# A change to a kernel

A Trainium2 kernel in raw Bass. Each change is traced through the code before it is run; then its result is given, and at the end why.

## The inputs

From the reference program:

~~~python
kernel_name = 'mk_cond_resid_d4_seqx_r8_717b29'
~~~

The reference program's inputs, by name, type and shape:

~~~text
x: float32 [32, 32, 512]
itok_B_0_15: int32 [32]
itok_B_0_2: int32 [32]
itok_B_3_7: int32 [32]
itok_Bx16_0_63: int32 [32, 16]
itok_B_207_1644: int32 [32]
L0_cond_weights: float32 [16, 32, 32]
L1_cond_W: float32 [512, 512]
L1_cond_lora_A: float32 [5, 512, 32]
L1_cond_lora_B_w: float32 [512, 32]
L2_cond_weight: float32 [8, 512, 512]
L3_cond_Wq: float32 [4096, 512]
L3_cond_Wk: float32 [1024, 512]
L3_cond_Wv: float32 [1024, 512]
L3_cond_Wo: float32 [512, 4096]
L3_cond_q_norm_w: float32 [128]
L3_cond_k_norm_w: float32 [128]
L3_cond_k_cache: float32 [64, 32, 8, 128]
L3_cond_v_cache: float32 [64, 32, 8, 128]
~~~

## The kernel

This version passes the check below. Parts that the changes do not touch are left out, as marked.

~~~python
from contextlib import ExitStack
import concourse.bass as bass
import numpy as np
from concourse import mybir
F32 = mybir.dt.float32
F32R = mybir.dt.float32r
I32 = mybir.dt.int32
ALU = mybir.AluOpType
ACT = mybir.ActivationFunctionType
AX_X = mybir.AxisListType.X
P = 128
BANK = 512
B, S, H = 32, 32, 512
TOK = B * S
TT = TOK // P
BT = P // S
KC = H // P
# ... lines 18 to 20 left out
NE = 8
D, HQ, HK = 128, 32, 8
REP = HQ // HK
QW = REP * D
WE = QW + 2 * D
QK = QW + D
PAGES, PS, NPP = 64, 32, 16
L = NPP * PS
KEYS = L + S
NCH = L // P
# ... lines 31 to 37 stand in the diff
HALF = D // 2
MASKED = 1e30
# ... lines 40 to 42 left out
IN_RANGE = "the block table holds numbers of pages"
PI_IN = float(np.nextafter(np.float32(np.pi), np.float32(0.0)))
def f32(ap):
    return ap.bitcast(F32)
# ... lines 47 to 54 stand in the diff
        return self.ctx.enter_context(self.nc.semaphore(f"{self.prefix}_{name}"))
def three_pass(pe, out, w_hi, w_lo, x_hi, x_lo, first, last):
# ... lines 57 to 63 stand in the diff
        w0 = room[:, 3 * TT * P:].rearrange("p (t c) -> p t c", t=TT)
        low_t = room[:, 0:TT * P].rearrange("p (t c) -> p t c", t=TT)
        bw_t = room[:, TT * P:TT * P + H]
        idx = m.sb("idx", [1, 2, B], I32)
# ... lines 68 to 73 left out
        bw_n = m.sb("bw_n", [R, H])
        lab_i = m.sb("lab_i", [P, B], I32)
        lab = m.sb("lab", [P, TT])
# ... lines 77 to 83 stand in the diff
        picked = [[w2a[:, r, b] for b in range(BT)] for r in range(2)]
        picked.append([x[:, i * H:(i + 1) * H] for x in spare for i in range(2)])
# ... lines 86 to 166 left out
        def load_w0(eng, engine, part):
            eng.wait_ge(idx_in, 32)
            eng.wait_ge(w0_zero, 1)
            tiles = W0_TILES[part]
            for b, s in enumerate(states(engine, tiles), tiles[0] * BT):
                t, r = b // BT, slice((b % BT) * S, (b % BT + 1) * S)
                eng.dma_start(w0[r, t, r], inp["L0_cond_weights"][bass.ds(s, 1)].rearrange("a c d -> (a c) d")).then_inc(w0_in[part], 16)
        with nc.Block() as block:
            @block.sync
            def _(sp):
# ... lines 177 to 187 left out
                for e in range(NE):
                    sp.dma_start(w2t[:, e], inp["w2_t"][e].rearrange("(k p) o -> p k o", p=P)).then_inc(w2_in, 16)
# ... lines 190 to 195 left out
                sp.dma_start(len_i[:], inp["itok_B_207_1644"].partition_broadcast(P)).then_inc(rope_in, 16)
                for t in range(TT):
                    sp.wait_ge(x_new, 2 * TT + t + 1)
                    sp.dma_start(x3_d[t], x[:, t, :]).then_inc(x3_out, 16)
                sp.wait_ge(x3_out, 16 * TT)
                sp.wait_ge(w_in, 16)
            @block.gpsimd
            def _(pool):
                g = nc.gpsimd
                g.memset(w0, 0.0).then_inc(w0_zero, 1)
                g.memset(ident[:], 0.0).then_inc(ident_made, 1)
# ... lines 207 to 219 left out
                def table(i, half, values, weights):
# ... lines 221 to 228 left out
            def _(pe):
                def end(u, ins):
# ... lines 231 to 284 left out
            def _(act):
                load_w0(act, mybir.EngineType.Activation, 0)
                def pick(g):
# ... lines 288 to 290 left out
                    for b in BY_ACT[k]:
                        act.activation(picked[g % SLOTS][b], adapter_rows(t, b, k, adapter), ACT.Copy).then_inc(picked_act, 1)
                for i, u in enumerate(uses):
# ... lines 294 to 298 left out
                    if u in split_no:
# ... lines 300 to 302 left out
                        act.activation(xT_hi[:, :, j * P:(j + 1) * P], bank[:].rearrange("p (k t) -> p k t", k=KC),
                                       ACT.Copy).then_inc(split_hi, 1)
                    elif kind == "low" and j < KC:
                        if j == 0:
                            act.wait_ge(w1_in, 16)
                        act.activation(w1_hi[:, j, :], w1n[:, j, :], ACT.Copy).then_inc(w1_hi_done, 1)
                    elif kind == "L1" and j == TT - 3:
                        adapter = adapters(mybir.EngineType.Activation)
                        act.wait_ge(w2_in, 16 * NE)
                        for g in range(SLOTS):
                            pick(g)
                    elif kind == "x2T":
# ... lines 315 to 319 left out
                        act.activation(x2t[j % 2], bank[:].rearrange("p (k t) -> p k t", k=KC), ACT.Copy).then_inc(x2_turned, 1)
# ... lines 321 to 324 left out
            def _(dve):
# ... lines 326 to 375 left out
                for i, u in enumerate(uses):
# ... lines 377 to 385 left out
                    if u == ("L1", TT - 1):
                        adapter = adapters(mybir.EngineType.DVE)
                        dve.wait_ge(w2_in, 16 * NE)
# ... lines 389 to 426 left out
def pages_of(nc, table, b, first, count, engine):
    return nc.values_load_multi_w_load_instructions(table[0:1, bass.ds(b * NPP + first, count)], engines=[engine],
                                                    min_val=0, max_val=PAGES - 1,
                                                    skip_runtime_bounds_check_because=IN_RANGE)[1]
def load_new_keys(eng, q_d, k_d, b, q, tile, sem):
# ... lines 432 to 440 stand in the diff
    eng.dma_start(tile[r, j // PPT, :], v_pages[bass.ds(page, 1)].rearrange("a s c -> (a s) c")).then_inc(sem, 16)
# ... lines 442 to 457 stand in the diff
        power = m.sb("power", [P, REP + 1])
        floor = m.sb("floor", [P, REP + 1])
        qst = [m.sb(f"qst{i}", [P, BT, ST]) for i in range(2)]
        vst = [m.sb(f"vst{i}", [P, D]) for i in range(4)]
        ps = [m.psum(f"ps{i}", [P, 2 * BANK]) for i in range(2)]
        pt = m.psum("pt", [P, 2 * BANK])
        w_in = [w_in0, m.sem("w_in1")]
# ... lines 465 to 475 left out
        turned = m.sem("turned")
# ... lines 477 to 481 left out
        UNROLL = 2 * TT
# ... lines 483 to 492 left out
        with nc.Block() as block:
            @block.sync
            def _(sp):
                sp.sem_inc(stage_free, 2)
                load_head(sp, inp, 1, wn[1][:], w_in[1])
                sp.dma_start(table[:], inp["itok_Bx16_0_63"].rearrange("(a b) j -> a (b j)", a=1)).then_inc(ids_in, 16)
                sp.wait_ge(ids_in, 16)
                def body(it, j, tail):
                    n, c, t, slot = it * UNROLL + j, it * 2 + j // TT, j % TT, j // TT
# ... lines 502 to 513 left out
                    sp.dma_start(v_d[tile, bass.ds(c, 1), :, :].rearrange("b a s d -> (b a) s d"), vst[j % 4][:]).then_inc(stored, 16)
                    if last_head:
                        for i in VALUES_IN[t]:
                            load_value_page(sp, inp, vc0, i, pages0[i], v_in0)
                        for i in KEYS_IN[t]:
                            load_key_page(sp, inp, kT0, i, pages0[i], kq_in0)
                    sp.wait_ge(stored, (n + 1) * 48)
# ... lines 521 to 527 stand in the diff
            @block.tensor
            def _(pe):
                def multiply(j):
                    t, slot = j % TT, j // TT % 2
# ... lines 532 to 540 left out
                def body(it, j, tail):
                    n, c, t, slot = it * UNROLL + j, it * 2 + j // TT, j % TT, j // TT
# ... lines 543 to 550 left out
                    for h in range(REP + 1):
                        o = pt[:, h * P:(h + 1) * P]
                        last = pe.transpose(o, qn[j % 2][:, h * P:(h + 1) * P], ident[:])
                    last.then_inc(turned, 1)
                loop(pe, body)
# ... lines 556 to 561 stand in the diff
                def squares(j, n):
                    act.wait_ge(mm_done, n + 1)
                    if not isinstance(n, int) or n >= 2:
                        act.wait_ge(reduced, n - 1)
                    act.activation(sq[j % 2][:, 0:QW], ps[j % 2][:, 0:QW], ACT.Square).then_inc(q_squared, 1)
                    act.wait_ge(k_roped, n + 1)
                    act.activation(sq[j % 2][:, QW:QK], ps[j % 2][:, QW:QK], ACT.Square).then_inc(squared, 1)
                    if not isinstance(n, int) or n >= 4:
                        act.wait_ge(stage_free, n - 1)
                    act.activation(vst[j % 4][:], ps[j % 2][:, QK:WE], ACT.Copy).then_inc(v_staged, 1)
                squares(0, 0)
                squares(1, 1)
                def body(it, j, tail):
                    n, c, t, slot = it * UNROLL + j, it * 2 + j // TT, j % TT, j // TT
                    if split_at(t, tail and slot == 1):
                        if t == 0:
                            act.wait_ge(w_in[1 - slot], (it + 1 + slot) * 16)
                        k = SPLIT_AT[t]
                        act.activation(wt_hi[1 - slot][:, k, :], wn[1 - slot][:, k, :], ACT.Copy).then_inc(w_hi_done, 1)
                    if not (tail and j >= UNROLL - 2):
                        squares(j + 2, n + 2)
                    act.wait_ge(turned, n + 1)
# ... lines 584 to 587 left out
                    act.activation(qst[j % 2][:, :, QS:ST], k_src, ACT.Copy).then_inc(q_staged, 1)
                loop(act, body)
            @block.vector
            def _(dve):
# ... lines 592 to 598 left out
                def rope(j, n):
# ... lines 600 to 610 left out
                    v.tensor_tensor(tb[s][:, QW + HALF:QK], k[:, lo], sn_k[:, t, hi], ALU.mult).then_inc(k_roped, 1)
# ... lines 612 to 616 left out
                    v.tensor_reduce(ss[s][:], sq[s][:].rearrange("p (h d) -> p h d", h=REP + 1), AX_X, ALU.add).then_inc(reduced, 1)
                rope(0, 0)
                rope(1, 1)
                def body(it, j, tail):
                    n, c, t, slot = it * UNROLL + j, it * 2 + j // TT, j % TT, j // TT
# ... lines 622 to 628 left out
            def _(pool):
                g = nc.gpsimd
                g.memset(power[:], -0.5)
                g.memset(floor[:], D * EPS).then_inc(pool_step, 1)
                pool.wait_ge(pool_step, 1)
                def body(it, j, tail):
                    n, s = it * UNROLL + j, j % 2
                    pool.wait_ge(roped, n + 1)
                    g.tensor_tensor(ta[s][:], ta[s][:], tb[s][:], ALU.add).then_inc(pool_step, 1)
# ... lines 638 to 645 left out
                    g.tensor_tensor(rows(qn), rows(ta), r, ALU.mult).then_inc(normed, 1)
                loop(pool, body)
SL = 8
# ... lines 649 to 660 stand in the diff
        KA, KB = PA * PS, (PG - PA) * PS
        PAD = 2 * KA
        kT = [kT0, m.sb("kT1", [P, PG, HK, PS])]
        k_hi = [m.sb(f"k_hi{i}", [P, PG, PS], F32R) for i in range(SPLITS)]
# ... lines 665 to 667 left out
        vc = [vc0, m.sb("vc1", [P, NCH, HK * D])]
        q = [q0, m.sb("q1", [P, HK, QS])]
        vd = [m.sb(f"vd{i}", [P, HK // GROUP, D]) for i in range(2)]
# ... lines 671 to 686 stand in the diff
        lens_ready = m.sem("lens_ready")
        kq_in = [kq_in0, m.sem("kq_in1")]
        v_in = [v_in0, m.sem("v_in1")]
        k_hi_done = m.sem("k_hi_done")
# ... lines 691 to 697 stand in the diff
        may_reduce = m.sem("may_reduce")
        scored = m.sem("scored")
# ... lines 700 to 702 left out
        turned = m.sem("turned")
        new_turned = m.sem("new_turned")
# ... lines 705 to 710 left out
        gathered = m.sem("gathered")
        valued = m.sem("valued")
        o_staged = m.sem("o_staged")
        o_stored = [m.sem(f"o_stored{i}") for i in range(2)]
# ... lines 715 to 718 left out
            return (j // GROUP * (GROUP + 1) + GROUP) % 2
        def load_keys(eng, b, slot, pages):
# ... lines 721 to 744 stand in the diff
                        if not tail:
# ... lines 746 to 757 stand in the diff
                for half in range(2):
# ... lines 759 to 767 stand in the diff
                g.iota(key_no[:, 0:L], pattern=[[1, L]], base=0, channel_multiplier=0,
# ... lines 769 to 795 stand in the diff
                for j in range(UNROLL):
                    body(B // 2 - 1, j, False, True)
            @block.tensor
            def _(pe):
                def scores(j, n, group):
                    i, x = j % 2, j % SPLITS
                    qh, ql = (a[j // GROUP % 2][:, j % GROUP, :] for a in (q_hi, q_lo))
                    if j % GROUP == 0:
                        pe.wait_ge(q_split, (group + 1) * GROUP)
                    pe.wait_ge(k_split, n + 1)
                    three_pass(pe, ps[i][:, 0, 0:KA], qh, ql, k_hi[x][:, 0:PA, :], k_lo[x][:, 0:PA, :], True, True)
# ... lines 807 to 818 stand in the diff
                    pe.transpose(bank[:, P:2 * P], inv[:, half * P:(half + 1) * P], ident[:]).then_inc(inv_turned, 1)
                def values(j, n):
                    s, h = j // HK % 2, j % HK
                    cols = slice(h * D, (h + 1) * D)
# ... lines 823 to 826 left out
                def new_values(j, group):
                    s, g = j // HK % 2, j // GROUP % 2
                    pe.wait_ge(new_kept, group + 1)
                    pe.matmul(po[g][:], vd[s][:, g, :], pnT[g][:].rearrange("p h q -> p (h q)"), start=False,
                              stop=True).then_inc(valued, GROUP)
# ... lines 832 to 839 left out
                def body(it, j, tail):
                    n = it * UNROLL + j
                    b = it * 2 + j // HK
                    group = it * (UNROLL // GROUP) + j // GROUP
                    late = tail and j + 2 >= UNROLL
# ... lines 845 to 852 stand in the diff
                        scores(j + AHEAD, n + AHEAD, group + 1)
                    if j % GROUP == GROUP - 2:
# ... lines 855 to 860 left out
                    if not late:
# ... lines 862 to 865 left out
                        elif x % GROUP == 1:
                            pe.wait_ge(new_kept, group + 1)
# ... lines 868 to 873 left out
                for j in range(UNROLL):
                    body(B // 2 - 1, j, True)
# ... lines 876 to 888 stand in the diff
                    v.tensor_scalar(mask[slot][:], key_no[:], lens[:, bass.ds(b, 1)], MASKED, ALU.is_ge, ALU.mult).then_inc(masked, 1)
                def q_part(g, it):
                    s, h = g * GROUP // HK % 2, g * GROUP % HK
                    return q[s][:, h:h + GROUP, :], q_hi[g % 2], q_lo[g % 2]
                def split_q_hi(g, it, group):
# ... lines 894 to 900 stand in the diff
                    dve.wait_ge(q_hi_done, group + 1)
                    src, hi, lo = q_part(g, it)
                    v.tensor_tensor(lo[:], src, f32(hi[:]), ALU.subtract).then_inc(q_split, GROUP)
                def minimum(j, n, b):
# ... lines 905 to 917 stand in the diff
                    v.reciprocal(inv[:, bass.ds(b * HK, HK)], total[s][:]).then_inc(inverted, 1)
                def keep(j, n):
                    dve.wait_ge(turned, n + 1)
# ... lines 921 to 930 left out
                minimum(1, 1, 0)
# ... lines 932 to 940 stand in the diff
                        keep(j + 1, n + 1)
                    if not (tail and g >= UNROLL // GROUP):
                        if j % GROUP == 0:
# ... lines 944 to 956 stand in the diff
                for j in range(UNROLL):
                    body(B // 2 - 1, j, True)
# ... lines 959 to 973 stand in the diff
                    for h in range(GROUP):
                        r = slice(h * S, (h + 1) * S)
                        a = act.activation(pnT[j // GROUP % 2][r, h, :], pt[new_bank_of(j)][r, 0:P], ACT.Copy)
                    a.then_inc(new_kept, 1)
                def keep_inv(half, j):
                    act.wait_ge(inv_turned, half + 1)
                    act.activation(invT[:, half, :], pt[new_bank_of(j)][:, P:2 * P], ACT.Copy).then_inc(inv_kept, 1)
                def split_k(j, n, it):
# ... lines 982 to 1022 stand in the diff
    UNROLL = 2 * Q
    CS = CH // SL
# ... lines 1025 to 1030 stand in the diff
        o_hi = [m.sb(f"o_hi{i}", [P, CQ, P], F32R) for i in range(2)]
        o_lo = [m.sb(f"o_lo{i}", [P, CQ, P], F32R) for i in range(2)]
        inv = [room_b[:, i * BT * CQ * S:(i + 1) * BT * CQ * S].rearrange("p (b x) -> p b x", b=BT) for i in range(2)]
        x3, y = ([room[:, (2 * a + i) * H:(2 * a + i + 1) * H] for i in range(2)] for a in range(2))
        py = [m.psum(f"py{i}", [P, BANK]) for i in range(2)]
# ... lines 1036 to 1046 left out
        with nc.Block() as block:
            @block.sync
            def _(sp):
                def load_o(it, i):
# ... lines 1051 to 1053 left out
                    scale = inv_d[bass.ds(t * BT, BT), q * CQ * S:(q + 1) * CQ * S]
                    sp.dma_start(inv[s], scale.partition_broadcast(P)).then_inc(inv_in[s], 16)
                    if q == 0:
# ... lines 1057 to 1062 stand in the diff
                    load_wo(sp, inp, s, wn[s % 2], w_in[s % 2])
                    if s == 3:
                        load_o(0, 1)
                def store(t, s):
                    sp.wait_ge(summed, t + 1)
                    sp.dma_start(out_d[bass.ds(t, 1)].rearrange("a p h -> (a p) h"), y[s]).then_inc(stored[s], 16)
# ... lines 1069 to 1088 left out
            def _(pe):
# ... lines 1090 to 1107 left out
            def _(act):
                def split_w(q):
                    for c in range(q * CQ, (q + 1) * CQ, WG):
                        s = c // CS
                        act.wait_ge(w_in[s % 2], 16 * (s // 2 + 1))
                        act.activation(wt_hi[:, c:c + WG, :], wn[s % 2][:, c % CS:c % CS + WG, :], ACT.Copy).then_inc(w_hi, 1)
                def body(it, i):
# ... lines 1115 to 1120 left out
                    act.activation(dst, src, ACT.Copy).then_inc(o_hi_done, 1)
# ... lines 1122 to 1129 left out
            def _(pool):
# ... lines 1131 to 1140 left out
            def _(dve):
# ... lines 1142 to 1175 left out
def program(nc, inp, out):
    x3_d = nc.dram_tensor("x3_scratch", [TT, P, H], F32).ap()
    q_d = nc.dram_tensor("q_scratch", [B, HK, D, QS], F32).ap()
    k_d = nc.dram_tensor("k_scratch", [B, D, HK * S], F32).ap()
    v_d = nc.dram_tensor("v_scratch", [B, HK, S, D], F32).ap()
    o_d = nc.dram_tensor("o_scratch", [B, D, HK * P], F32).ap()
    inv_d = nc.dram_tensor("inv_scratch", [B * HK, P], F32).ap()
    with ExitStack() as ctx:
        m = Bench(nc, ctx, "all")
        ident = m.sb("ident", [P, P])
        room_a = m.sb("room_a", [P, PG * HK * PS])
# ... lines 1187 to 1209 stand in the diff
          "L3_cond_Wo", "L3_cond_q_norm_w", "L3_cond_k_norm_w", "L3_cond_k_cache", "L3_cond_v_cache"]
def inverse_frequencies():
    return (np.float32(1.0) / np.power(np.float32(THETA), np.arange(0, D, 2, dtype=np.float32) / np.float32(D))).astype(np.float32)
def laid_out(inputs):
    a = {n: np.asarray(inputs[n]) for n in INPUTS}
    heads = lambda n: a[n].reshape(HK, -1, H)
    rows = np.concatenate([heads("L3_cond_Wq"), heads("L3_cond_Wk"), heads("L3_cond_Wv")], axis=1)
    for n in ("L3_cond_Wq", "L3_cond_Wk", "L3_cond_Wv"):
# ... lines 1218 to 1224 stand in the diff
    a["w2_t"] = a.pop("L2_cond_weight").transpose(0, 2, 1)
    a["rope_inv_freq"] = inverse_frequencies()
# ... lines 1227 to 1238 left out
~~~

## The check

Each version is built for the chip and then run in the instruction-level simulator with its race detector on. The run must end, and the outputs must be finite and agree with the reference within bounds. A version can fail by a data race, a semaphore race, a deadlock, NaN or inf, wrong values, a read of memory that it has not written, or a refusal by the build. The simulator fills memory that was never written with NaN and refuses most reads of bytes that still belong to an earlier tile.

## Change 1, to the kernel above

~~~diff
--- before.py
+++ after.py
@@ -31,7 +31,8 @@
 PPT = P // PS
 QS = REP * S
 PG = NPP + 1
-POOL_PAGES = 6
+EARLY_PAGES = 44
+COPIES = {"dve": range(0, 6), "act": range(6, 11), "pool": range(11, 16)}
 ST = QS + S
 THETA, EPS = 10000.0, 1e-6
 SCALE = float(1.0 / np.sqrt(D))
@@ -47,8 +48,8 @@
 class Bench:
     def __init__(self, nc, ctx, prefix):
         self.nc, self.ctx, self.prefix = nc, ctx, prefix
-    def sb(self, name, shape, dt=F32):
-        return self.ctx.enter_context(self.nc.sbuf_tensor(f"{self.prefix}_{name}", shape, dt))
+    def sb(self, name, shape, dt=F32, side=None):
+        return self.ctx.enter_context(self.nc.sbuf_tensor(f"{self.prefix}_{name}", shape, dt, side=side))
     def psum(self, name, shape):
         return self.ctx.enter_context(self.nc.psum_tensor(f"{self.prefix}_{name}", shape, F32))
     def sem(self, name):
@@ -57,7 +58,7 @@
     pe.matmul(out, w_lo, x_hi, start=first, stop=False)
     pe.matmul(out, w_hi, x_lo, start=False, stop=False)
     return pe.matmul(out, w_hi, x_hi, start=False, stop=last)
-def stage_layers(nc, inp, ident, xT_hi, xT_lo, tabs, len_i, x, spare_a, spare_b, wn0, w_in, x3_d):
+def stage_layers(nc, inp, ident, xT_hi, xT_lo, tabs, len_i, x, spare_a, spare_b, w2t, wn0, w_in, x3_d):
     with ExitStack() as ctx:
         m = Bench(nc, ctx, "lay")
         room = tabs[:].rearrange("p a t d -> p (a t d)")
@@ -77,7 +78,6 @@
         lab_of = m.sb("lab_of", [P, LR])
         low_own = [m.sb(f"low_own{i}", [P, LR]) for i in range(2)]
         low = m.sb("low", [P, TT, P])
-        w2t = m.sb("w2t", [P, NE, KC, H])
         SLOTS = 3
         w2a = m.sb("w2a", [P, 2, BT, H])
         spare = spare_a[:, 0:2 * H], spare_b[:, 0:2 * H]
@@ -432,9 +432,10 @@
     eng.dma_start(q[:], q_d[bass.ds(b, 1)].rearrange("a h d x -> d (a h) x")).then_inc(sem, 16)
     eng.dma_start(tile[:, NPP].rearrange("p h t -> p (h t)"), k_d[bass.ds(b, 1)].rearrange("a d x -> (a d) x")).then_inc(sem, 16)
 def load_key_page(eng, inp, tile, j, page, sem):
-    k_pages = inp["k_cache_t"].rearrange("g d h s -> g d (h s)")
     eng.dma_start(tile[:, j].rearrange("p h t -> p (h t)"),
-                  k_pages[bass.ds(page, 1)].rearrange("a d x -> (a d) x")).then_inc(sem, 16)
+                  inp["k_cache_t"][:, bass.ds(page, 1), :].rearrange("d a x -> d (a x)")).then_inc(sem, 16)
+def load_cache(eng, inp, cache, first, end, sem):
+    eng.dma_start(cache[:, first:end, :], inp["k_cache_t"][:, first:end, :]).then_inc(sem, 16)
 def load_value_page(eng, inp, tile, j, page, sem):
     v_pages = inp["L3_cond_v_cache"].rearrange("g s h d -> g s (h d)")
     r = slice(j % PPT * PS, (j % PPT + 1) * PS)
@@ -442,16 +443,13 @@
 def load_head(eng, inp, c, tile, sem):
     src = inp["wqkv_t"][bass.ds(c, 1)].rearrange("a (k p) e -> p (a k) e", p=P)
     eng.dma_start(tile, src).then_inc(sem, 16)
-def stage_project(nc, inp, ident, xT_hi, xT_lo, tabs, wn0, w_in0, table, q0, kT0, vc0, kq_in0, v_in0, q_d, k_d, v_d):
+def stage_project(nc, inp, ident, xT_hi, xT_lo, tabs, wn0, w_in0, table, q0, kT0, vc0, kq_in0, v_in0, cache, kc_in, wn1, work, q_d, k_d, v_d):
     with ExitStack() as ctx:
         m = Bench(nc, ctx, "prj")
-        wn = [wn0, m.sb("wn1", [P, KC, WE])]
+        wn = [wn0, wn1]
         wt_hi = [m.sb(f"wt_hi{i}", [P, KC, WE], F32R) for i in range(2)]
         wt_lo = [m.sb(f"wt_lo{i}", [P, KC, WE], F32R) for i in range(2)]
-        sq = [m.sb(f"sq{i}", [P, QK]) for i in range(2)]
-        ta = [m.sb(f"ta{i}", [P, QK]) for i in range(2)]
-        tb = [m.sb(f"tb{i}", [P, QK]) for i in range(2)]
-        qn = [m.sb(f"qn{i}", [P, QK]) for i in range(2)]
+        sq, ta, tb, qn = ([work[:, (2 * a + i) * QK:(2 * a + i + 1) * QK] for i in range(2)] for a in range(4))
         ss = [m.sb(f"ss{i}", [P, REP + 1]) for i in range(2)]
         rs = [m.sb(f"rs{i}", [P, REP + 1]) for i in range(2)]
         rstd = [m.sb(f"rstd{i}", [P, REP + 1]) for i in range(2)]
@@ -521,7 +519,7 @@
                     sp.sem_inc(stage_free, 1)
                     if last_head and t == 1:
                         load_new_keys(sp, q_d, k_d, 0, q0, kT0, kq_in0)
-                VALUES_IN = [range(0, 2), range(2, 4), (4,), (5,), (6,), (7,), (8,), (9,)]
+                VALUES_IN = [range(t * NPP // TT, (t + 1) * NPP // TT) for t in range(TT)]
                 KEYS_IN = [(), (), range(0, 4), range(4, 8), range(8, 12), range(12, 16), (), ()]
                 pages0 = pages_of(nc, table, 0, 0, NPP, mybir.EngineType.SP)
                 loop(sp, body)
@@ -556,6 +554,8 @@
             @block.scalar
             def _(act):
                 act.sem_inc(q_staged, 2)
+                for i in range(4):
+                    load_cache(act, inp, cache, i * EARLY_PAGES // 4, (i + 1) * EARLY_PAGES // 4, kc_in)
                 act.wait_ge(w_in[0], 16)
                 for k in range(KC):
                     act.activation(wt_hi[0][:, k, :], wn[0][:, k, :], ACT.Copy).then_inc(w_hi_done, 1)
@@ -649,12 +649,14 @@
 def load_wo(eng, inp, s, tile, sem):
     w = HQ * D // SL
     eng.dma_start(tile[:], inp["wo_t"][s * w:(s + 1) * w].rearrange("(c p) o -> p c o", p=P)).then_inc(sem, 16)
-def stage_attend(nc, inp, ident, table, len_i, wo, wo_in, q0, kT0, vc0, kq_in0, v_in0, q_d, k_d, v_d, o_d, inv_d):
+def stage_attend(nc, inp, ident, table, len_i, wo, wo_in, q0, kT0, vc0, kq_in0, v_in0, cache, kc_in, q_d, k_d, v_d, o_d, inv_d):
     GROUP = 4
     UNROLL = 2 * HK
     AHEAD = 4
     SPLITS = 4
     EARLY = 7
+    RING = 4
+    KQ_FIRST, KQ_NEXT = 16 * (PG + 1), 32
     with ExitStack() as ctx:
         m = Bench(nc, ctx, "att")
         PA = (PG + 1) // 2
@@ -671,16 +673,15 @@
         lens = m.sb("lens", [P, B])
         key_no = m.sb("key_no", [P, PAD])
         mask = [m.sb(f"mask{i}", [P, PAD]) for i in range(2)]
-        neg = [m.sb(f"neg{i}", [P, PAD]) for i in range(2)]
         nmax = [m.sb(f"nmax{i}", [P, 1]) for i in range(2)]
-        prob = [m.sb(f"prob{i}", [P, GROUP, KEYS]) for i in range(2)]
+        prob = [m.sb(f"prob{i}", [P, PAD]) for i in range(RING)]
         pn = [m.sb(f"pn{i}", [P, GROUP, S]) for i in range(2)]
         total = [m.sb(f"total{i}", [P, HK]) for i in range(2)]
         inv = m.sb("inv", [P, B * HK])
         invT = m.sb("invT", [P, 2, P])
         pT = [m.sb(f"pT{i}", [P, NCH, P]) for i in range(2)]
         pnT = [m.sb(f"pnT{i}", [P, GROUP, P]) for i in range(2)]
-        ost = [m.sb(f"ost{i}", [P, HK, P]) for i in range(2)]
+        ost = [m.sb(f"ost{i}", [P, GROUP, P]) for i in range(2)]
         ps = [m.psum(f"ps{i}", [P, 2, BANK]) for i in range(2)]
         pt = [m.psum(f"pt{i}", [P, BANK]) for i in range(2)]
         po = [m.psum(f"po{i}", [P, BANK]) for i in range(2)]
@@ -691,7 +692,7 @@
         q_hi_done = m.sem("q_hi_done")
         k_split = m.sem("k_split")
         q_split = m.sem("q_split")
-        v_pool_in = [m.sem(f"v_pool_in{i}") for i in range(2)]
+        copied = {who: m.sem(f"copied_{who}") for who in COPIES}
         numbered = m.sem("numbered")
         padded = m.sem("padded")
         masked = m.sem("masked")
@@ -721,24 +722,33 @@
             load_new_keys(eng, q_d, k_d, b, q[slot], kT[slot], kq_in[slot])
             for j, page in enumerate(pages):
                 load_key_page(eng, inp, kT[slot], j, page, kq_in[slot])
+        def staged_page(slot, j):
+            return kT[slot][:, j].rearrange("p h t -> p (h t)")
+        def cached_page(page):
+            return cache[:, bass.ds(page, 1), :].rearrange("p a x -> p (a x)")
         def load_new_values(eng, b, slot):
             eng.dma_start(vd[slot][:], v_d[bass.ds(b, 1)].rearrange("a (g h) s d -> (a h s) g d", g=HK // GROUP)
                           ).then_inc(v_in[slot], 16)
         def load_values(eng, b, slot, pages):
             load_new_values(eng, b, slot)
-            for j in range(NPP - POOL_PAGES):
+            for j in range(NPP):
                 load_value_page(eng, inp, vc[slot], j, pages[j], v_in[slot])
         with nc.Block() as block:
             @block.sync
             def _(sp):
-                for slot in range(2):
-                    sp.sem_inc(o_stored[slot], 16)
+                for i in range(2):
+                    sp.sem_inc(o_stored[i], 16)
                 pages = pages_of(nc, table, 1, 0, NPP, mybir.EngineType.SP)
                 load_new_values(sp, 0, 0)
                 load_keys(sp, 1, 1, pages)
+                load_cache(sp, inp, cache, EARLY_PAGES, PAGES, kc_in)
                 load_values(sp, 1, 1, pages)
-                for i in range(2):
-                    load_wo(sp, inp, i, wo[i], wo_in[i])
+                load_wo(sp, inp, 0, wo, wo_in)
+                def store_out(b, g):
+                    sp.wait_ge(o_staged, b * (HK // GROUP) + g + 3)
+                    cols = slice(g * GROUP * P, (g + 1) * GROUP * P)
+                    sp.dma_start(o_d[bass.ds(b, 1), :, cols].rearrange("a d x -> (a d) x"),
+                                 ost[g][:].rearrange("p h x -> p (h x)")).then_inc(o_stored[g], 16)
                 def body(it, tail):
                     for slot in range(2):
                         b = it * 2 + slot
@@ -746,12 +756,12 @@
                             pages = pages_of(nc, table, b + 2, 0, NPP, mybir.EngineType.SP)
                             sp.wait_ge(q_split, (b + 1) * HK)
                             sp.wait_ge(k_split, (b + 1) * HK)
-                            load_keys(sp, b + 2, slot, pages)
+                            load_new_keys(sp, q_d, k_d, b + 2, q[slot], kT[slot], kq_in[slot])
+                        store_out(b, 0)
+                        if not tail:
                             sp.wait_ge(valued, (b + 1) * HK)
                             load_values(sp, b + 2, slot, pages)
-                        sp.wait_ge(o_staged, (b + 1) * (HK // GROUP) + 2)
-                        sp.dma_start(o_d[bass.ds(b, 1)].rearrange("a d x -> (a d) x"),
-                                     ost[slot][:].rearrange("p h x -> p (h x)")).then_inc(o_stored[slot], 16)
+                        store_out(b, 1)
                 with sp.Fori(0, B // 2 - 1) as it:
                     body(it, False)
                 body(B // 2 - 1, True)
@@ -759,9 +769,9 @@
                     sp.wait_ge(inv_kept, half + 1)
                     sp.dma_start(inv_d[half * P:(half + 1) * P, :], invT[:, half, :]).then_inc(inv_stored, 16)
                 sp.wait_ge(inv_stored, 32)
-                for slot in range(2):
-                    sp.wait_ge(o_stored[slot], (B // 2 + 1) * 16)
-                    sp.wait_ge(wo_in[slot], 16)
+                for i in range(2):
+                    sp.wait_ge(o_stored[i], (B + 1) * 16)
+                sp.wait_ge(wo_in, 16)
             @block.gpsimd
             def _(pool):
                 g = nc.gpsimd
@@ -769,27 +779,24 @@
                        allow_small_or_imprecise_dtypes=True).then_inc(numbered, 1)
                 g.memset(key_no[:, L:KEYS], -1.0).then_inc(numbered, 1)
                 g.memset(key_no[:, KEYS:PAD], MASKED).then_inc(numbered, 1)
-                pages0 = pages_of(nc, table, 0, NPP - POOL_PAGES, POOL_PAGES, mybir.EngineType.Pool)
-                def load_first(pages):
-                    for i in pages:
-                        load_value_page(pool, inp, vc[0], NPP - POOL_PAGES + i, pages0[i], v_pool_in[0])
+                pool.sem_inc(copied["pool"], 2 * len(COPIES["pool"]))
                 def split(j, n):
                     pool.wait_ge(k_hi_done, n + 1)
                     g.tensor_tensor(k_lo[j % SPLITS][:], kT[j // HK % 2][:, :, j % HK, :], f32(k_hi[j % SPLITS][:]),
                                     ALU.subtract).then_inc(k_split, 1)
                 def body(it, j, first, tail):
+                    b, h = j // HK, j % HK
                     split(j, it * UNROLL + j)
-                    i = (j % HK + 1) % HK
-                    b = j // HK + (i < 1)
-                    if i < POOL_PAGES and not (first and b < 1) and not (tail and b >= 2):
-                        page, = pages_of(nc, table, it * 2 + b, NPP - POOL_PAGES + i, 1, mybir.EngineType.Pool)
-                        if not (first and b < 2):
-                            pool.wait_ge(valued, (it * 2 + b - 1) * HK)
-                        load_value_page(pool, inp, vc[b % 2], NPP - POOL_PAGES + i, page, v_pool_in[b % 2])
+                    if h < len(COPIES["pool"]) and not (first and b == 0) and not (tail and b == 1):
+                        i = COPIES["pool"][h]
+                        page, = pages_of(nc, table, it * 2 + b + 1, i, 1, mybir.EngineType.Pool)
+                        if first and h == 0:
+                            pool.wait_ge(kc_in, 16 * 5)
+                        if h == 0:
+                            pool.wait_ge(k_split, (it * 2 + b) * HK)
+                        g.tensor_copy(staged_page((b + 1) % 2, i), cached_page(page)).then_inc(copied["pool"], 1)
                 for j in range(UNROLL):
                     body(0, j, True, False)
-                    if j in (1, 2):
-                        load_first(range((j - 1) * POOL_PAGES // 2, j * POOL_PAGES // 2))
                 with pool.Fori(1, B // 2 - 1) as it:
                     for j in range(UNROLL):
                         body(it, j, False, False)
@@ -807,12 +814,12 @@
                     three_pass(pe, ps[i][:, 1, 0:KB], qh, ql, k_hi[x][:, PA:PG, :], k_lo[x][:, PA:PG, :],
                                True, True).then_inc(scored, 1)
                 def turn(j, bank):
-                    p = prob[j // GROUP % 2][:, j % GROUP, :]
+                    p = prob[j % RING]
                     for c in range(NCH):
                         t = pe.transpose(bank[:, c * P:(c + 1) * P], p[:, c * P:(c + 1) * P], ident[:])
                     t.then_inc(turned, 1)
                 def turn_new(j, group, bank):
-                    pe.wait_ge(gathered, group + 1)
+                    pe.wait_ge(gathered, (group + 1) * GROUP)
                     pe.transpose(bank[:, 0:P], pn[j // GROUP % 2][:].rearrange("p h t -> p (h t)"), ident[:]).then_inc(new_turned, 1)
                 def turn_inv(half, bank):
                     pe.wait_ge(inverted, (half + 1) * B // 2)
@@ -845,8 +852,7 @@
                     if j % GROUP == 0:
                         pe.wait_ge(o_staged, group + 1)
                     if j % HK == 0:
-                        pe.wait_ge(v_in[j // HK], (it + 1) * (PG - POOL_PAGES) * 16)
-                        pe.wait_ge(v_pool_in[j // HK], (it + 1) * POOL_PAGES * 16)
+                        pe.wait_ge(v_in[j // HK], (it + 1) * PG * 16)
                     values(j, n)
                     if not (tail and j + AHEAD >= UNROLL):
                         pe.wait_ge(maxed, n + 3)
@@ -876,13 +882,14 @@
             @block.vector
             def _(dve):
                 v = nc.vector
+                dve.sem_inc(copied["dve"], 2 * len(COPIES["dve"]))
                 for i in range(2):
                     v.memset(ps[i][:, 1, KB:KA], 0.0).then_inc(padded, 1)
                 v.tensor_copy(lens[:], len_i[:]).then_inc(lens_ready, 1)
                 for slot in range(2):
                     v.memset(pnT[slot][:], 0.0).then_inc(zeroed, 1)
                 def smallest(j):
-                    halves = [a.rearrange("p (a k) -> p a k", a=2) for a in (neg[j % 2][:], mask[j // HK % 2][:])]
+                    halves = [a.rearrange("p (a k) -> p a k", a=2) for a in (prob[j % RING][:], mask[j // HK % 2][:])]
                     v.tensor_tensor_reduce(halves[0], halves[1], ps[j % 2][:, :, 0:KA], 1.0, 3.0e38,
                                            ALU.add, ALU.min, nmax[j % 2][:]).then_inc(maxed, 1)
                 def make_mask(b, slot):
@@ -894,7 +901,7 @@
                     if not isinstance(group, int) or group >= 2:
                         dve.wait_ge(scored, (group - 1) * GROUP)
                     if g * GROUP % HK == 0:
-                        dve.wait_ge(kq_in[g * GROUP // HK % 2], (it + g * GROUP // UNROLL + 1) * 16 * (PG + 1))
+                        dve.wait_ge(kq_in[g * GROUP // HK % 2], (it + g * GROUP // UNROLL) * KQ_NEXT + KQ_FIRST)
                     src, hi, lo = q_part(g, it)
                     v.tensor_copy(hi[:], src).then_inc(q_hi_done, 1)
                 def split_q_lo(g, it, group):
@@ -905,13 +912,18 @@
                     dve.wait_ge(scored, n + 1)
                     if not isinstance(n, int) or n >= 2:
                         dve.wait_ge(exped, n - 1)
+                    if not isinstance(n, int) or n >= RING:
+                        dve.wait_ge(turned, n - RING + 1)
+                        dve.wait_ge(gathered, n - RING + 1)
                     if j % HK == 0:
                         dve.wait_ge(masked, b + 1)
                     dve.sem_inc(may_reduce, 1)
                     smallest(j)
-                def gather(j, n):
+                def gather(j, n, group):
+                    if j % GROUP == 0 and (not isinstance(group, int) or group >= 2):
+                        dve.wait_ge(new_turned, group - 1)
                     dve.wait_ge(exped, n + 1)
-                    v.tensor_copy(pn[j // GROUP % 2][:], prob[j // GROUP % 2][:, :, L:KEYS]).then_inc(gathered, 1)
+                    v.tensor_copy(pn[j // GROUP % 2][:, j % GROUP, :], prob[j % RING][:, L:KEYS]).then_inc(gathered, 1)
                 def invert(j, n, b):
                     s = j // HK % 2
                     dve.wait_ge(exped, n + 1)
@@ -932,9 +944,19 @@
                 make_mask(1, 1)
                 keep(0, 0)
                 minimum(2, 2, 0)
+                gather(0, 0, 0)
+                gather(1, 1, 0)
+                def copy_page(it, j, pages):
+                    slot, h = j // HK, j % HK - 2
+                    if h == 0:
+                        dve.wait_ge(kc_in, 16 * 5)
+                        dve.wait_ge(k_split, (it * 2 + slot + 1) * HK)
+                    v.tensor_copy(staged_page(slot, COPIES["dve"][h]), cached_page(pages[h])).then_inc(copied["dve"], 1)
                 def body(it, j, tail):
                     n, g = it * UNROLL + j, j // GROUP + 2
                     group = it * (UNROLL // GROUP) + g
+                    if not tail and j % HK == 2:
+                        pages[:] = pages_of(nc, table, it * 2 + j // HK + 2, COPIES["dve"][0], len(COPIES["dve"]), mybir.EngineType.DVE)
                     if not (tail and j + 3 >= UNROLL):
                         minimum(j + 3, n + 3, it * 2 + (j + 3) // HK)
                     if not (tail and j + 1 >= UNROLL):
@@ -944,13 +966,16 @@
                             split_q_hi(g, it, group)
                         if j % GROUP == 2:
                             split_q_lo(g, it, group)
-                    if j % GROUP == 1:
-                        gather(j + 2, n + 2)
+                    if not (tail and j + 2 >= UNROLL):
+                        gather(j + 2, n + 2, it * (UNROLL // GROUP) + (j + 2) // GROUP)
                     if j % HK == HK - 3:
                         invert(j + 2, n + 2, it * 2 + j // HK)
                     if not tail and j % HK == HK - 4:
                         dve.wait_ge(maxed, n + 4)
                         make_mask(it * 2 + 2 + j // HK, j // HK)
+                    if not tail and 2 <= j % HK < 2 + len(COPIES["dve"]):
+                        copy_page(it, j, pages)
+                pages = []
                 with dve.Fori(0, B // 2 - 1) as it:
                     for j in range(UNROLL):
                         body(it, j, False)
@@ -959,15 +984,15 @@
             @block.scalar
             def _(act):
                 act.sem_inc(o_staged, 2)
+                act.sem_inc(copied["act"], 2 * len(COPIES["act"]))
                 act.wait_ge(zeroed, 2)
-                def exps(j, n, b, group):
+                def exps(j, n, b):
                     s, h = j // HK % 2, j % HK
-                    if j % GROUP == 0 and (not isinstance(group, int) or group >= 2):
-                        act.wait_ge(new_turned, group - 1)
                     if h == 0 and (not isinstance(b, int) or b >= 2):
                         act.wait_ge(inverted, b - 1)
                     act.wait_ge(maxed, n + 1)
-                    act.activation(prob[j // GROUP % 2][:, j % GROUP, :], neg[j % 2][:, 0:KEYS], ACT.Exp, bias=nmax[j % 2][:, 0:1], scale=-1.0,
+                    x = prob[j % RING][:, 0:KEYS]
+                    act.activation(x, x, ACT.Exp, bias=nmax[j % 2][:, 0:1], scale=-1.0,
                                    accum_out=total[s][:, h:h + 1]).then_inc(exped, 1)
                 def keep_new(j, group):
                     act.wait_ge(new_turned, group + 1)
@@ -982,41 +1007,53 @@
                     if not isinstance(n, int) or n >= SPLITS:
                         act.wait_ge(scored, n - SPLITS + 1)
                     if j % HK == 0:
-                        act.wait_ge(kq_in[j // HK % 2], (it + j // UNROLL + 1) * 16 * (PG + 1))
+                        act.wait_ge(kq_in[j // HK % 2], (it + j // UNROLL) * KQ_NEXT + KQ_FIRST)
+                        for who in COPIES:
+                            act.wait_ge(copied[who], (it * 2 + j // HK + 1) * len(COPIES[who]))
                     act.activation(k_hi[j % SPLITS][:], kT[j // HK % 2][:, :, j % HK, :], ACT.Copy).then_inc(k_hi_done, 1)
                 split_k(0, 0, 0)
                 split_k(1, 1, 0)
-                exps(0, 0, 0, 0)
+                exps(0, 0, 0)
                 split_k(2, 2, 0)
                 split_k(3, 3, 0)
-                exps(1, 1, 0, 0)
-                exps(2, 2, 0, 0)
+                exps(1, 1, 0)
+                exps(2, 2, 0)
                 for i in range(SPLITS, EARLY):
                     split_k(i, i, 0)
+                def copy_page(it, j, pages):
+                    slot, h = j // HK, j % HK - 2
+                    if h == 0:
+                        act.wait_ge(kc_in, 16 * 5)
+                        act.wait_ge(k_split, (it * 2 + slot + 1) * HK)
+                    act.activation(staged_page(slot, COPIES["act"][h]), cached_page(pages[h]), ACT.Copy).then_inc(copied["act"], 1)
                 def body(it, j, tail):
                     n = it * UNROLL + j
                     group = it * (UNROLL // GROUP) + j // GROUP
+                    if not tail and j % HK == 2:
+                        pages[:] = pages_of(nc, table, it * 2 + j // HK + 2, COPIES["act"][0], len(COPIES["act"]), mybir.EngineType.Activation)
                     if j % GROUP == GROUP - 1:
                         if tail and j in INV_AT:
                             keep_inv(INV_AT.index(j), j)
                         keep_new(j, group)
                     if not (tail and j + 3 >= UNROLL):
-                        exps(j + 3, n + 3, it * 2 + (j + 3) // HK, group + (j % GROUP + 3) // GROUP)
+                        exps(j + 3, n + 3, it * 2 + (j + 3) // HK)
                     if not (tail and j + EARLY >= UNROLL):
                         split_k(j + EARLY, n + EARLY, it)
+                    if not tail and 2 <= j % HK < 2 + len(COPIES["act"]):
+                        copy_page(it, j, pages)
                     if j % GROUP == GROUP - 1:
                         g = j // GROUP
                         act.wait_ge(valued, (group + 1) * GROUP)
-                        if g % 2 == 0:
-                            act.wait_ge(o_stored[j // HK], (it + 1) * 16)
-                        act.activation(ost[j // HK][:, g % 2 * GROUP:(g % 2 + 1) * GROUP, :],
+                        act.wait_ge(o_stored[g % 2], (it * 2 + j // HK + 1) * 16)
+                        act.activation(ost[g % 2][:],
                                        po[g % 2][:].rearrange("p (h q) -> p h q", h=GROUP), ACT.Copy).then_inc(o_staged, 1)
+                pages = []
                 with act.Fori(0, B // 2 - 1) as it:
                     for j in range(UNROLL):
                         body(it, j, False)
                 for j in range(UNROLL):
                     body(B // 2 - 1, j, True)
-def stage_output(nc, inp, ident, wn, w_in, room, room_b, o_d, inv_d, x3_d, out_d):
+def stage_output(nc, inp, ident, wo, wo_in, room, room_b, o_d, inv_d, x3_d, out_d):
     CH = HQ * D // P
     Q = 4
     CQ = CH // Q
@@ -1025,6 +1062,8 @@
     WG = 2
     with ExitStack() as ctx:
         m = Bench(nc, ctx, "out")
+        wn = [wo, m.sb("wn1", [P, HQ // SL, H])]
+        w_in = [wo_in, m.sem("w_in1")]
         wt_hi = m.sb("wt_hi", [P, CH, H], F32R)
         wt_lo = m.sb("wt_lo", [P, CH, H], F32R)
         o_n = [m.sb(f"o_n{i}", [P, BT, CQ * S]) for i in range(2)]
@@ -1057,6 +1096,7 @@
                         x = x3_d[bass.ds(t, 1)].rearrange("a p h -> (a p) h")
                         sp.dma_start(x3[i // Q % 2], x).then_inc(x3_in[i // Q % 2], 16)
                 load_o(0, 0)
+                load_wo(sp, inp, 1, wn[1], w_in[1])
                 for s in range(2, SL):
                     sp.wait_ge(w_hi, (s - 1) * CS // WG)
                     sp.wait_ge(w_lo, (s - 1) * CS // WG)
@@ -1187,23 +1227,30 @@
         room_b = m.sb("room_b", [P, NCH * HK * D])
         x = room_a[:, 0:TT * H].rearrange("p (t h) -> p t h", t=TT)
         wn0 = room_b[:, 0:KC * WE].rearrange("p (k e) -> p k e", k=KC)
+        wn1 = room_a[:, 0:KC * WE].rearrange("p (k e) -> p k e", k=KC)
         kT0 = room_a[:].rearrange("p (j h t) -> p j h t", j=PG, h=HK)
         vc0 = room_b[:].rearrange("p (c x) -> p c x", c=NCH)
         q0 = m.sb("q0", [P, HK, QS])
-        kq_in0, v_in0 = m.sem("kq_in0"), m.sem("v_in0")
+        kq_in0, v_in0, kc_in = m.sem("kq_in0"), m.sem("v_in0"), m.sem("kc_in")
         table = m.sb("table", [1, B * NPP], I32)
         len_i = m.sb("len_i", [P, B], I32)
-        with ExitStack() as early:
-            e = Bench(nc, early, "early")
-            xT_hi = e.sb("xT_hi", [P, KC, TOK], F32R)
-            xT_lo = e.sb("xT_lo", [P, KC, TOK], F32R)
-            tabs = e.sb("tabs", [P, 4, TT, D])
-            w_in = e.sem("w_in")
-            stage_layers(nc, inp, ident, xT_hi, xT_lo, tabs, len_i, x, q0[:].rearrange("p h q -> p (h q)"), room_b[:, KC * WE:], wn0, w_in, x3_d)
-            stage_project(nc, inp, ident, xT_hi, xT_lo, tabs, wn0, w_in, table, q0, kT0, vc0, kq_in0, v_in0, q_d, k_d, v_d)
-        wo = [m.sb(f"wo{i}", [P, HQ // SL, H]) for i in range(2)]
-        wo_in = [m.sem(f"wo_in{i}") for i in range(2)]
-        stage_attend(nc, inp, ident, table, len_i, wo, wo_in, q0, kT0, vc0, kq_in0, v_in0, q_d, k_d, v_d, o_d, inv_d)
+        with ExitStack() as far:
+            f = Bench(nc, far, "far")
+            cache = f.sb("cache", [P, PAGES, HK * PS], side="right")
+            cells = cache[:].rearrange("p g x -> p (g x)")
+            w2t = cells.rearrange("p (e k o) -> p e k o", e=NE, k=KC)
+            work = cells[:, EARLY_PAGES * HK * PS:]
+            with ExitStack() as early:
+                e = Bench(nc, early, "early")
+                xT_hi = e.sb("xT_hi", [P, KC, TOK], F32R)
+                xT_lo = e.sb("xT_lo", [P, KC, TOK], F32R)
+                tabs = e.sb("tabs", [P, 4, TT, D])
+                w_in = e.sem("w_in")
+                stage_layers(nc, inp, ident, xT_hi, xT_lo, tabs, len_i, x, q0[:].rearrange("p h q -> p (h q)"), room_b[:, KC * WE:], w2t, wn0, w_in, x3_d)
+                stage_project(nc, inp, ident, xT_hi, xT_lo, tabs, wn0, w_in, table, q0, kT0, vc0, kq_in0, v_in0, cache, kc_in, wn1, work, q_d, k_d, v_d)
+            wo = m.sb("wo", [P, HQ // SL, H])
+            wo_in = m.sem("wo_in")
+            stage_attend(nc, inp, ident, table, len_i, wo, wo_in, q0, kT0, vc0, kq_in0, v_in0, cache, kc_in, q_d, k_d, v_d, o_d, inv_d)
         stage_output(nc, inp, ident, wo, wo_in, room_a, room_b, o_d, inv_d.rearrange("(b h) q -> b (h q)", b=B), x3_d, out.rearrange("(t b) s h -> t (b s) h", b=BT))
 INPUTS = ["x", "itok_B_0_15", "itok_B_0_2", "itok_B_3_7", "itok_Bx16_0_63", "itok_B_207_1644", "L0_cond_weights",
           "L1_cond_W", "L1_cond_lora_A", "L1_cond_lora_B_w", "L2_cond_weight", "L3_cond_Wq", "L3_cond_Wk", "L3_cond_Wv",
@@ -1218,7 +1265,7 @@
         del a[n]
     a["wqkv_t"] = rows.transpose(0, 2, 1)
     a["wo_t"] = a.pop("L3_cond_Wo").T
-    a["k_cache_t"] = a.pop("L3_cond_k_cache").transpose(0, 3, 2, 1)
+    a["k_cache_t"] = a.pop("L3_cond_k_cache").transpose(3, 0, 2, 1).reshape(D, PAGES, HK * PS)
     a["w1_t"] = a.pop("L1_cond_W").T
     a["lora_a_t"] = a.pop("L1_cond_lora_A").transpose(1, 0, 2).reshape(H, LR)
     a["lora_b_t"] = a.pop("L1_cond_lora_B_w").T
~~~

### Trace

1. The diff, in order:
- Constants: `POOL_PAGES` goes; `EARLY_PAGES = 44` and `COPIES` (dve 0-5, act 6-10, pool 11-15) arrive.
- `Bench.sb` takes `side`.
- stage_layers receives `w2t` as an argument.
- Key pages come from a new layout `[d, g, (h s)]`; `load_cache` is new.
- stage_project: `wn1` and `work` become views; `sq, ta, tb, qn` lie in `work`; all 16 value pages load early; act issues four cache loads on `kc_in`.
- stage_attend: `neg` goes, `prob` becomes a ring of 4, `ost` is one per group half; `copied` semaphores; SP, pool, DVE, act and PE waits change.
- stage_output: one inherited `wo`, one own `wn1`.
- program: `cache` at side right, with views `w2t` and `work`.
- laid_out: transposed cache.

2. Shapes. `cache` is 64·8·32 = 16384 floats per partition. `w2t` needs 8·4·512 = 16384, equal. `work` starts at column 44·256 = 11264, leaving 5120; the eight buffers need 8·640 = 5120, equal. `wn1` takes 4·768 = 3072 of `room_a`'s 4352.

3. Space in stage_project, bytes per partition. Base: ident 512, room_a 17408, room_b 16384, q0 4096, table 2048, len_i 128 = 40576. With cache 65536: 106112. With xT_hi, xT_lo and tabs (49152): 155264. wt_hi and wt_lo add 49152: 204416. qst 5120 and vst 2048 give 211584. Eight tiny tensors add at most 256 with 32-byte rounding: 211840. The Trainium skill's SBUF page gives about 208 KiB, 212992. It fits.

4. Space in stage_attend. 106112 + wo 8192 = 114304. kT1 17408, k_hi 8704, and the unprinted k_lo and q_hi/q_lo taken as 8704 and 8192: 157312. vc1 16384, q1 4096, vd 2048: 179840. lens 128, key_no 2304, mask 4608, nmax about 64: 186944. prob 9216, pn 1024, total 64, inv 1024, invT 1024: 199296. pT, pnT and ost, 4096 each: 211584. This fits too. stage_output keeps two 8192-byte weight slots as before, and cache is freed from the other side, so its sum is unchanged. stage_layers merely moves w2t's 65536 bytes.

5. Layout. The source of the cache is `[g, s, h, d]`, as the value cache rearrange shows. `.transpose(3, 0, 2, 1)` gives d, g, h, s, and the reshape gives 256 entries in h, s order. `kT0` reads `(j h t)`, so a page copy lands correctly.

6. Does `wn1` collide with `kT0` in `room_a`? New keys at t = 1 of the last head go to columns 4096-4351, beyond 3072. Pages 0-3 arrive at t = 2. Head 7's weights were split during head 6, and SP has already waited for `stored` of head 7's tiles, which follow the matmuls on those splits. x was stored under `sp.wait_ge(x3_out, 16 * TT)` before the block ended. The lines for later head loads are left out.

7. Cache loads. Act loads 0-43 while `work` uses 44-63: disjoint. SP loads 44-63 in the next block. `kc_in` totals 5·16 = 80, and every waiter asks for 80, so no partial completion can satisfy it.

8. Key semaphore. Batches 0 and 1 each raise `kq_in` by 16·18 = 288 = `KQ_FIRST`. Later batches raise it 32. Act and DVE ask for 288 at the first visit of a slot, 320 at the second, and 288 + 32·15 = 768 at the last. SP reloads only after `q_split` and `k_split` reach (b+1)·8, behind both waits.

9. Copies, write after read. DVE and act at it = 0, j = 2 fill batch 2 in slot 0 after `k_split` ≥ 8. Act's reads precede `k_hi_done`, which precedes pool's read and increment, so all readers are covered. At j = 10 batch 3 needs 16. Pool at j = 8 fills batch 2 with `k_split` ≥ 8; at it = 1, j = 0, batch 3 with 16. The last is tail b = 0, batch 31; b = 1 is skipped.

10. Copies, read after write. `split_k(16)` waits for 18, 15 and 15: initial 12, 10, 10 plus 6, 5, 5. It runs in act body 9, after DVE bodies 2-7 and act bodies 2-6; pool finishes at j = 12, needing k_hi 12 from act body 5. Batch 3 at act body 17 needs DVE body 15 and pool n = 20, whose k_hi comes from act body 13. Pool's subtract follows act's wait through `k_hi_done`.

11. Can the new `k_split` waits close a cycle? DVE body 2 needs k_split 8, so `split_k(7)` in act body 0, needing scored 4 and, before it, maxed 4 from DVE body 0. DVE body 10 needs `split_k(15)` in act body 8, after maxed 12 from DVE body 8 and scored 12 from PE body 7. All lie behind. No cycle.

12. The prob ring. `minimum(n)` overwrites slot n-4. It waits `turned` and `gathered` ≥ n-3 and `exped` ≥ n-1. For n = 4 that is turned 1, gathered 1, exped 3. In body n the minimum is n+3, asking gathered n, while gathers through n+1 are issued already. The Exp is in place over the same elements, then PE reads after it.

13. gather. Index 0 and 1 are traced before the loop; body j does j+2; the tail stops at 15. `turn_new` wants (group+1)·4; for group 0 the fourth gather is in DVE body 1, where the single gather used to sit. Overwriting `pn` waits new_turned ≥ group-1, which protects group-2's transpose. gather(n+2) needs exps(n+2) from act body n-1. For n = 4 that lies behind `keep_new(3)`, fed by gathered 4 from DVE body 1. It advances.

14. Values. `v_in` per batch: 1 + 16 loads = 17·16 = PG·16; slot 0's first 16 came from stage_project. Reload waits for `valued` ≥ (b+1)·8.

15. Output staging. Group b·2+g leaves o_staged at b·2+g+3, what `store_out` asks. Act waits `o_stored[g]` ≥ (b+1)·16: 16 preset plus the b previous stores. Final (B+1)·16 = 528 = 16 + 512. SP's order, keys, store 0, values, store 1, never waits on something act can reach only after it.

16. Names and operands. `pages` is bound before either body runs. Pool copies touch only SBUF, as the engine requires. stage_output loads `wn[1]` itself with its own `w_in1` before s = 2. The page number registers are loaded per engine. The handling of `side=` is not settled by the printed lines.

17. Forecast: no fault found. The riskiest access is the overwrite of a key slot by three engines while act and pool may still read it; `wait_ge(k_split, (it * 2 + slot + 1) * HK)` closes it for DVE and act, `wait_ge(k_split, (it * 2 + b) * HK)` for pool, and the three `copied` waits close the read side. The tight space remains the main doubt.

Verdict before the run: it passes the check (chance of passing: 83 in 100).

### Result

The version passed the check.

## Why change 1 passed

A near version deadlocked:

~~~text
DeadlockException: Deadlock detected!
simulate(): machine quiescent with 38 timeline(s) still parked — deadlock:
  core 0 I-5852: parked on SemWait { wait: SyncWait { sync_type: semaphore, id: 165, ant_name: Some("att_q_split"), wait_mode: sem_ge_reg, wait_value: None, wait_reg: Some("SP_tmp_5849") }, receive_overhead_ns: 0 }
  core 0 I-6143: parked on SemWait { wait: SyncWait { sync_type: semaphore, id: 162, ant_name: Some("att_k_hi_done"), wait_mode: sem_ge_imm, wait_value: Some(1), wait_reg: None }, receive_overhead_ns: 35 }
[cut]
~~~

From that version to this one:

~~~diff
--- before.py
+++ after.py
@@ -883,4 +883,5 @@
             def _(dve):
                 v = nc.vector
+                dve.sem_inc(copied["dve"], 2 * len(COPIES["dve"]))
                 for i in range(2):
                     v.memset(ps[i][:, 1, KB:KA], 0.0).then_inc(padded, 1)
@@ -946,5 +947,4 @@
                 gather(0, 0, 0)
                 gather(1, 1, 0)
-                dve.sem_inc(copied["dve"], 2 * len(COPIES["dve"]))
                 def copy_page(it, j, pages):
                     slot, h = j // HK, j % HK - 2
~~~

The easiest place to break is the start. Act's `split_k(0, 0, 0)` now waits on every `copied` semaphore for one batch's count: 6 from DVE, 5 from act, 5 from pool. No engine copies a page for batches 0 and 1, so only the presets can meet those waits.

In the passing version `dve.sem_inc(copied["dve"], 2 * len(COPIES["dve"]))` is DVE's first instruction and gives 12. The act and pool presets also stand ahead of their engines' first waits on this path.

The near version put DVE's preset after `gather(1, 1, 0)`, behind `minimum(2, 2, 0)` and its `scored` wait. That closes a ring. Act waits for `copied["dve"]` ≥ 6, so `k_hi_done` stays 0 and pool's `split` makes no `k_split`. PE then cannot score, and DVE never reaches its preset.

The message shows I-6143 parked on `att_k_hi_done` ≥ 1, which fits pool's first `split`. I-5852, on `att_q_split` through an SP register, is likely SP's reload wait, a consequence. Act's and DVE's own parked waits are not among the printed lines; the two-hunk difference supplies that link. The rule comes from the code: one engine's instructions run in order, so an increment behind a blocked wait cannot release it.

The trace in hindsight. The cause behind the near version was only partly reached. Step 10 counts "initial 12, 10, 10" for `split_k(16)`, but neither it nor step 11 asks whether the 12 arrives before `split_k(0)`, which needs 6. Step 11 tests only the new `k_split` waits for a cycle. Steps 8, 9, 12, 14 and 15 recount correctly and close the other main risks.

Step 4 took the shapes of `k_lo`, `q_hi` and `q_lo` from left-out lines, and step 6 left the later head loads open. The pass settles, for this build and simulator, the doubts over space and `side=`. It settles nothing about the chip, which was not run.

To carry over. When a change adds a wait that the first trips meet only through a preset, check that the preset stands on its engine ahead of every wait that depends, through the other engines, on the waiter; the total alone is not enough.
